# A change to a kernel

A Trainium2 kernel in raw Bass. Each change is traced through the code before it is run; then its result is given, and at the end why.

## The inputs

From the reference program:

~~~python
kernel_name = 'mk_lm_tower_d1_tok_ids1024_r4_6ead93'
~~~

The reference program's inputs, by name, type and shape:

~~~text
x: int32 [4, 1024]
L0_tok_emb_table: float32 [2000, 256]
L0_tok_Wq: float32 [4, 256, 64]
L0_tok_bq: float32 [4, 64]
L0_tok_Wk: float32 [4, 256, 64]
L0_tok_bk: float32 [4, 64]
L0_tok_Wv: float32 [4, 256, 64]
L0_tok_bv: float32 [4, 64]
L0_tok_Wf: float32 [256, 256]
L0_tok_bf: float32 [256]
L0_attn_Wq: float32 [256, 1024]
L0_attn_Wkv: float32 [256, 2048]
L0_attn_Wout: float32 [1024, 256]
L0_attn_b_out: float32 [256]
L0_attn_pos_emb: float32 [64, 64]
L0_ffn_router_w: float32 [8, 256]
L0_ffn_w1: float32 [8, 256, 1024]
L0_ffn_w2: float32 [8, 1024, 256]
~~~

## The kernel

This version passes the check below. Parts that the changes do not touch are left out, as marked.

~~~python
from contextlib import ExitStack
import concourse.bass as bass
from concourse import mybir
F32 = mybir.dt.float32
I32 = mybir.dt.int32
U32 = mybir.dt.uint32
ALU = mybir.AluOpType
ACT = mybir.ActivationFunctionType
AX = mybir.AxisListType.X
ds = bass.ds
P = 128
B, S, D = 4, 1024, 256
R = B * S
T = S // P
NT = R // P
KC = D // P
HB = 512
H1, DH = 4, 64
H2 = 16
NPAIR = B * H2 // 2
EPS = 1e-5
TMAX = DH
E, FF, TOPK = 8, 1024, 2
NR = R * TOPK
FC = FF // P
class Count:
    def __init__(self, eng, sem, base=0):
        self.eng, self.sem, self.base, self.n = eng, sem, base, 0
    def inc(self, instruction):
        self.n += 1
        instruction.then_inc(self.sem, 1)
    def link(self, instruction):
        self.inc(instruction)
        self.eng.wait_ge(self.sem, self.base + self.n)
def bcast(ap, shape):
    return ap.to_broadcast(shape)
# ... lines 37 to 49 left out
def token_stage(nc, keep, ids, emb, pos, wq, bq, wk, bk, wv, bv, wf, bf, b_out):
    with ExitStack() as ctx:
        def sb(name, shape, dt=F32):
            return ctx.enter_context(nc.sbuf_tensor(name, shape, dt))
        def sem(name):
            return ctx.enter_context(nc.semaphore(name))
# ... lines 56 to 73 left out
        work = [ctx.enter_context(nc.psum_tensor(f"work1_{i}", [P, HB], F32)) for i in range(2)]
        score = [ctx.enter_context(nc.psum_tensor(f"score1_{i}", [P, S], F32)) for i in range(2)]
        zp = ctx.enter_context(nc.psum_tensor("zp1", [P, S], F32))
# ... lines 77 to 91 left out
        n_act = sum(j[3] == "act" for j in jobs)
        n_dve = len(jobs) - n_act
        nb = len(work)
        def done_before(j, who):
            return sum(k[3] == who for k in jobs[:j])
        def first(name):
            return next(j for j, k in enumerate(jobs) if k[0] == name)
# ... lines 99 to 116 left out
        def _(pool):
            pool.wait_ge(s_ids, 16)
            for b in range(B):
                for t in range(b * T, (b + 1) * T):
                    pool.indirect_dma_start(rows[:, t, :], None, emb,
                                            bass.IndirectOffsetOnAxis(ap=ids_sb[:, t:t + 1], axis=0)).then_inc(s_gather, 16)
                pool.wait_ge(s_gather, 16 * (b + 1) * T)
                pool.sem_inc(s_batch, 1)
# ... lines 125 to 142 left out
                def head_max(h):
                    for t in range(T):
                        k = h * T + t
                        dve.wait_ge(s_score, b * H1 * T + k + 1)
                        nc.vector.reduce_max(mx[:, t:t + 1], score[k % 2][:, :], AX).then_inc(s_mx, 1)
                        dve.wait_ge(s_mx, b * H1 * T + k + 1)
                        nc.vector.tensor_scalar(nmx[:, h % 2, t:t + 1], mx[:, t:t + 1], -0.25, None, ALU.mult).then_inc(s_max, 1)
                def head_values(h):
                    dve.wait_ge(s_exp, b * H1 * T + (h + 1) * T)
                    dve_links.link(nc.vector.reciprocal(rsum[:, :], ssum[:, h % 2, :]))
                    nc.vector.tensor_tensor(
                        vs[:, h % 2, :, :], v[:, :, h * DH:(h + 1) * DH],
                        rsum[:, :].rearrange("p (t o) -> p t o", o=1).to_broadcast([P, T, DH]), ALU.mult).then_inc(s_vs, 1)
# ... lines 156 to 165 left out
                def norm(i, src, dst, done):
                    def root(last):
                        last.then_inc(s_var, 1)
                        dve.wait_ge(s_root, b * 3 + i + 1)
                    layernorm_rows(nc, dve_links.link, done, src, dst, T, stats, mv, rstd, root, lambda: nc.vector.tensor_copy(rstd[:, 0:1], stats[:, T - 1, 0:1]))
# ... lines 171 to 191 left out
                def empty(j, dst, func=ACT.Copy, **kw):
                    act.wait_ge(s_tr, b * n_act + done_before(j, "act") + 1)
                    nc.scalar.activation(dst, work[j % nb][:, :], func, **kw).then_inc(s_xT, 1)
# ... lines 195 to 218 left out
                def root(i):
                    act.wait_ge(s_var, b * 3 + i + 1)
                    nc.scalar.activation(rstd[:, :], mv[:, :, 1], ACT.Sqrt, bias=keep.eps[:, :]).then_inc(s_root, 1)
# ... lines 222 to 235 left out
                def bank(j):
                    k = j - nb
                    if k >= 0:
                        who = jobs[k][3]
                        pe.wait_ge(s_xT if who == "act" else s_v,
                                   b * (n_act if who == "act" else n_dve) + done_before(k, who) + 1)
                    return work[j % nb]
                def full(j, last):
                    last.then_inc(s_tr if jobs[j][3] == "act" else s_vp, 1)
                def transposes(j, src, c, h):
                    w = bank(j)
                    for i in range(4):
                        last = nc.tensor.transpose(w[:, i * P:(i + 1) * P],
                                                   src[:, 4 * h + i, c * P:(c + 1) * P], keep.ident[:, :])
                    full(j, last)
# ... lines 251 to 270 left out
                def scores(h, t):
                    k = h * T + t
                    if k >= 2:
                        pe.wait_ge(s_exp, b * H1 * T + k - 1)
                    for n in range(2):
                        last = nc.tensor.matmul(score[k % 2][:, n * HB:(n + 1) * HB], kT[:, h, t * P:(t + 1) * P],
                                                qT[:, h // 2, n * HB:(n + 1) * HB], start=True, stop=True)
                    last.then_inc(s_score, 1)
                def products(t):
                    for n in range(2):
                        for e in range(2):
                            last = nc.tensor.matmul(zp[e * DH:(e + 1) * DH, n * HB:(n + 1) * HB], vs[:, e, t, :],
                                                    probs[:, e, t, n * HB:(n + 1) * HB], start=(t == 0), stop=(t == T - 1))
                    last.then_inc(s_z, 1)
                def back(g):
                    pe.wait_ge(s_zc, b * 2 + g + 1)
                    for h in range(2):
                        j = first("back") + 2 * g + h
                        w = bank(j)
                        for i in range(4):
                            t = 4 * h + i
                            last = nc.tensor.transpose(w[:, i * P:(i + 1) * P], xT[:, g, t * P:(t + 1) * P], keep.ident[:, :])
                        full(j, last)
# ... lines 294 to 329 left out
PER, RISE = 5, 2
BLOCKS = (TMAX // RISE)
TAIL = BLOCKS * PER
BODY = S - TAIL
def hinge_blocks():
    out = []
    l = 1
    while True:
        a0 = next((a for a in range(BLOCKS) if 0.61 * PER * (a + 1) + 0.3 > RISE * a + l), BLOCKS)
        a1 = (TMAX - 1 - l) // RISE
        if a0 > a1:
            return out
        out.append((l, a0, a1 + 1))
        l += 1
HINGES = hinge_blocks()
N_RELU = 4
POOL = [n for n in range(1, 18) if n % 2]
N_POOL = len(POOL)
CHECK_AT = 2
GROUPS = T
RING = 4
NBANK = 6
SLOTS = 4
def cope_tables():
    import numpy as np
    low = RISE * (np.arange(TAIL) // PER)
    most = np.full(TAIL, 1e30, np.float32)
    for a in range(BLOCKS):
        covered = max((l for l, a0, a1 in HINGES if a0 <= a < a1), default=0)
        if RISE * a + covered < TMAX - 1:
            most[a * PER:(a + 1) * PER] = covered + 1
    return np.stack([(0.5 * (np.arange(TAIL) + 1) - low).astype(np.float32), most])
def cope_stage(nc, keep, a, saved):
    with ExitStack() as ctx:
        def sb(name, shape, dt=F32):
            return ctx.enter_context(nc.sbuf_tensor(name, shape, dt))
        def sem(name):
            return ctx.enter_context(nc.semaphore(name))
# ... lines 368 to 384 left out
        f = [sb(f"f{i}", [P, T, TAIL]) for i in range(2)]
        relu = [sb(f"relu{i}", [P, T * PER * max(a1 - a0 for l, a0, a1 in HINGES[i::N_RELU])]) for i in range(N_RELU)]
        pieces = sb("pieces", [P, T, TAIL])
        table = sb("table", [P, 2, TAIL])
# ... lines 389 to 392 left out
        slope, bend = sb("slope", [P, T, TMAX]), sb("bend", [P, T, TMAX])
# ... lines 394 to 397 left out
        bank = [ctx.enter_context(nc.psum_tensor(f"bank{i}", [P, HB], F32)) for i in range(NBANK)]
        pv = ctx.enter_context(nc.psum_tensor("pv", [P, S], F32))
# ... lines 400 to 406 left out
        s_part, s_padd, s_dadd = sem("hinge_for_pool"), sem("hinge_added_by_pool"), sem("hinge_added_by_dve")
# ... lines 408 to 412 left out
        def tail_jobs(s):
            return [("tail", s, i, "act") for i in range(3)] + [("ent", s, 0, "act")]
        def pair_jobs(s):
            return [[("pq", s, h, "act") for h in range(2)], [("pk", s, h, "act") for h in range(2)],
                    [("pv", s, h, "act") for h in range(2)], [("vtr", s, h, "act") for h in range(2)]]
        def body_jobs(m):
            first = [0, 2, 5, 8, 11, 14, 16, 16, 16]
            return range(first[m], first[m + 1])
# ... lines 421 to 443 left out
        def is_job(x):
            return x[0] != "PV"
        pro = [j for g in pro_plan for j in g]
        turn = [j for p in body_plan for g in p for j in g if is_job(j)]
        pad = -len(turn) % NBANK
        index = {}
        counts = {"act": 0, "dve": 0}
        last_of_bank = {}
        info = {}
        def place(part, jobs, first):
            n = {"act": 0, "dve": 0}
            pos = first
            for i, j in enumerate(jobs):
                n[j[3]] += 1
                info[(part, j)] = (pos % NBANK, n[j[3]], last_of_bank.get(pos % NBANK))
                last_of_bank[pos % NBANK] = (part, j)
                pos += 1
                if part == "turn" and i == len(jobs) // 2:
                    pos += pad
            return n
        n_pro = place("pro", pro, -len(pro))
        n_turn = place("turn", turn, 0)
        assert [j[3] for j in pro[-NBANK:]] == [j[3] for j in turn[-NBANK:]]
        class Place:
            def __init__(self, eng, part, it):
                self.eng, self.part, self.it = eng, part, it
            def at(self, who, n, part=None):
                part = part or self.part
                if part == "pro":
                    return n
                return n_pro[who] + self.it * n_turn[who] + n
            def job(self, j):
                return info[(self.part, j)]
            def head(self, sem, s, per, n):
                n += s * per + (per if sem in (s_pvm, s_es, s_copied, s_zero) else 0)
                assert n > 0
                self.eng.wait_ge(sem, n if self.part == "pro" else self.it * (SLOTS * per) + n)
        def pe_take(w, j):
            b, _, before = w.job(j)
            if before is None and w.part == "pro":
                return bank[b]
            part, prev = before
            who, n = prev[3], info[before][1]
            if part == w.part:
                w.eng.wait_ge(s_ra if who == "act" else s_rd, w.at(who, n))
            else:
                total = (n_pro if part == "pro" else n_turn)[who]
                w.eng.wait_ge(s_ra if who == "act" else s_rd, w.at(who, n - total))
            return bank[b]
        def pe_need(w, part, j):
            who, n = j[3], info[(part, j)][1]
            w.eng.wait_ge(s_ra if who == "act" else s_rd, w.at(who, n, part))
        def pe_job(w, j, b_of):
            kind, s, i, who = j
            ps = pe_take(w, j)
            if kind in ("pq", "pk", "pv"):
                x = ("pq", "pk", "pv").index(kind)
                for c in range(KC):
                    last = nc.tensor.matmul(ps[:, :], w_in[:, x, c, :], hT[:, c, ds(b_of * S + i * HB, HB)],
                                            start=(c == 0), stop=(c == KC - 1))
            elif kind == "vtr":
                pe_need(w, w.part, ("pv", s, 1, "act"))
                for n in range(4):
                    last = nc.tensor.transpose(ps[:, n * P:(n + 1) * P], vT[:, (4 * i + n) * P:(4 * i + n + 1) * P], ident[:, :])
            elif kind == "tail":
                for n, t in enumerate(range(3 * i, min(3 * i + 3, T))):
                    last = nc.tensor.matmul(ps[:, n * TAIL:(n + 1) * TAIL], q[s][:, t * P:(t + 1) * P], k[s][:, 0:TAIL],
                                            start=True, stop=True)
            elif kind == "ent":
                for t in range(T):
                    last = nc.tensor.matmul(ps[:, t * TMAX:(t + 1) * TMAX], q[s][:, t * P:(t + 1) * P], pos[:, :],
                                            start=True, stop=True)
            elif kind == "body":
                t, h = divmod(i, 2)
                last = nc.tensor.matmul(ps[:, 0:BODY // 2], q[s][:, t * P:(t + 1) * P],
                                        k[s][:, TAIL + h * (BODY // 2):TAIL + (h + 1) * (BODY // 2)], start=True, stop=True)
            elif kind == "row":
                for n in range(4):
                    last = nc.tensor.matmul(ps[DH:DH + 1, n * P:(n + 1) * P], shift[s % 2][:, 4 * i + n:4 * i + n + 1],
                                            ident[:, :], start=True, stop=True)
            elif kind == "tt":
                part, half = divmod(i, 2)
                c0, c1 = (0, P) if part == 0 else (P, TAIL)
                for n in range(4):
                    last = nc.tensor.transpose(ps[0:c1 - c0, n * P:(n + 1) * P], f[s % 2][:, 4 * half + n, c0:c1], ident[:, :])
            elif kind == "sT":
                m, h = divmod(i, 2)
                last = nc.tensor.matmul(ps[:, :], k[s][:, m * P:(m + 1) * P], q[s][:, h * HB:(h + 1) * HB], start=True, stop=True)
            elif kind == "sum":
                for t in range(T):
                    last = nc.tensor.matmul(ps[:, t:t + 1], esum[:, t * P:(t + 1) * P], one[:, :], start=True, stop=True)
            elif kind == "out":
                for n in range(2):
                    t = 2 * i + n
                    last = nc.tensor.matmul(ps[:, n * D:(n + 1) * D], prod[:, t * P:(t + 1) * P], wout[s][:, :], start=True, stop=True)
            last.then_inc(s_fa if who == "act" else s_fd, 1)
            return last
        block = ctx.enter_context(nc.Block())
        def pair_place(it, s):
            if s < 2:
                n = it * 2 + 1
            else:
                n = ((it + 1) % (NPAIR // 2)) * 2
            return n // (H2 // 2), n % (H2 // 2)
        @block.tensor
        def _(pe):
            pe.wait_ge(s_const, 16 * 3)
            pe.wait_ge(s_set, N_SET2)
            w = Place(pe, "pro", 0)
            for g in pro_plan:
                for j in g:
                    if j[0] == "pq" and j[2] == 0:
                        pe.wait_ge(s_w, 48)
                    if j[0] == "tail" and j[2] == 0:
                        pe_need(w, "pro", ("pk", 0, 1, "act"))
                    pe_job(w, j, 0)
            with pe.Fori(0, NPAIR // 2) as it:
                w = Place(pe, "turn", it)
                for s in range(SLOTS):
                    for gi, g in enumerate(body_plan[s]):
                        for j in g:
                            if j[0] == "PV":
                                p = j[2]
                                pe_need(w, "turn", ("sT", s, 4 * p + 3, "act") if p else ("tt", s, 3, "act"))
                                if p == 0:
                                    w.head(s_copied, s, 1, 0)
                                for h in range(2):
                                    for e in range(2):
                                        last = nc.tensor.matmul(pv[e * DH:(e + 1) * DH, h * HB:(h + 1) * HB], v[s][:, 2 * p + e, :],
                                                                ex[(2 * p + e) % RING][:, h * HB:(h + 1) * HB],
                                                                start=(p == 0), stop=(p == T // 2 - 1))
                                last.then_inc(s_pvm, 1)
                                continue
                            if j[0] == "row" and j[2] == 0:
                                w.head(s_m, s, 1, 1)
                            if j[0] == "tt" and j[2] == 0:
                                w.head(s_xt, s, 1, 1)
                            if j[0] == "sT" and j[2] == 2:
                                pe_need(w, "turn", ("row", s, 1, "act"))
                            if j[0] == "pq" and j[2] == 0:
                                pe.wait_ge(s_w, it * (2 * 48) + 48 * (2 + s // 2))
                            if j[0] == "tail" and j[2] == 0:
                                if s % 2 == 0:
                                    pe_need(w, "turn", ("pk", (s + 2) % SLOTS, 1, "act"))
                                w.head(s_zero, s, 1, 0)
                            if j[0] == "out" and j[2] == 0:
                                pe.wait_ge(s_wo, it * (2 * 64) + 64 * (1 + s // 2))
                            if j[0] == "sum":
                                w.head(s_es, s, T - 1, T - 1)
                                w.head(s_copied, s, 1, 1)
                            b_of = pe.snap(pair_place(it, s)[0]) if j[0] in ("pq", "pk", "pv") else 0
                            pe_job(w, j, b_of)
        def act_read(w, j):
            b, n, _ = w.job(j)
            w.eng.wait_ge(s_fa, w.at("act", n))
            return bank[b]
        def act_job(w, j):
            kind, s, i, _ = j
            ps = act_read(w, j)
            half = slice(i % 2 * HB, (i % 2 + 1) * HB)
            if kind in ("pq", "pk"):
                dst, scale = (q, 1.0) if kind == "pq" else (k, DH ** -0.5)
                for e in range(2):
                    last = nc.scalar.activation(dst[s + e][0:DH, half], ps[e * DH:(e + 1) * DH, :], ACT.Copy, scale=scale)
            elif kind == "pv":
                last = nc.scalar.activation(vT[:, half], ps[:, :], ACT.Copy)
            elif kind == "vtr":
                for e in range(2):
                    last = nc.scalar.activation(v[s + e][:, 4 * i:4 * i + 4, :],
                                                ps[:, :].rearrange("p (n d) -> p n d", n=4)[:, :, e * DH:(e + 1) * DH], ACT.Copy)
            elif kind == "tail":
                t0, t1 = 3 * i, min(3 * i + 3, T)
                src = ps[:, 0:(t1 - t0) * TAIL].rearrange("p (t c) -> p t c", t=t1 - t0)
                nc.scalar.activation(gate[:, t0:t1, :], src, ACT.Tanh, scale=0.5)
                last = nc.scalar.activation(f[s % 2][:, t0:t1, :], src, ACT.Copy)
            elif kind == "ent":
                last = nc.scalar.activation(ent[s % 2][:, :, :], ps[:, :].rearrange("p (t c) -> p t c", t=T), ACT.Copy)
            elif kind == "row":
                last = nc.scalar.activation(q[s][DH:DH + 1, half], ps[DH:DH + 1, :], ACT.Copy)
            elif kind == "tt":
                if i < 2:
                    last = nc.scalar.activation(ex[0][:, half], ps[:, :], ACT.Copy)
                else:
                    last = nc.scalar.activation(ex[1][0:TAIL - P, half], ps[0:TAIL - P, :], ACT.Copy)
            elif kind == "sT":
                m = i // 2
                last = nc.scalar.activation(ex[m % RING][:, half], ps[:, :], ACT.Exp)
            last.then_inc(s_ra, 1)
        def groups_of_hinges(m):
            cuts = [0, 0, 3, 6, 9, 13, 18, len(HINGES), len(HINGES)]
            return range(cuts[m], cuts[m + 1])
        N_PART = N_POOL + 1
        OWN = [n for n in range(1, len(HINGES)) if n not in POOL]
        N_DVE = len(OWN)
        def buffer_free(w, s, n):
            p, before = n - N_RELU, 0
            if p < 0:
                if w.part == "pro":
                    return
                before = 1
                p = max(x for x in range(len(HINGES)) if x % N_RELU == n % N_RELU)
            if p == 0:
                w.head(s_part, s - before, N_PART, 1)
            elif p in POOL:
                w.head(s_padd, s - before, N_POOL, POOL.index(p) + 1)
            else:
                w.head(s_dadd, s - before, N_DVE, OWN.index(p) + 1)
        def act_hinges(w, s, m):
            for n in groups_of_hinges(m):
                l, a0, a1 = HINGES[n]
                if n == 0:
                    w.head(s_p, s, 1, 1)
                buffer_free(w, s, n)
                cols = (a1 - a0) * PER
                nc.scalar.activation(relu[n % N_RELU][:, 0:T * cols].rearrange("p (t c) -> p t c", t=T),
                                     above[:, :, a0 * PER:a1 * PER], ACT.Relu, bias=keep.minus[:, l:l + 1]).then_inc(s_relu, 1)
        def act_check(w, s):
            w.head(s_over, s, 1, 1)
            w.head(s_gate, s, 1, 1)
            nc.scalar.activation(gate[:, :, :], above[:, :, :], ACT.Relu, scale=-1.0, accum_out=breach[:, s % 2, 0:1]).then_inc(s_seen, 1)
            w.head(s_seen, s, 3, 1)
            nc.scalar.activation(gate[:, :, :], over[:, :, :], ACT.Relu, accum_out=breach[:, s % 2, 1:2]).then_inc(s_seen, 1)
            w.head(s_seen, s, 3, 2)
            nc.scalar.activation(gate[:, :, 0], above[:, :, TAIL - 1], ACT.Relu, scale=-1.0, bias=lack[:, :],
                                 accum_out=breach[:, s % 2, 2:3]).then_inc(s_seen, 1)
        def ring_free(w, s, m):
            w.head(s_pvm, s, T // 2, (m - RING) // 2 + 1)
            w.head(s_es, s, T - 1, max(m - RING, 1) if m >= RING else m + 1 - RING)
        def tail_exp(w, s):
            w.head(s_m, s, 1, 1)
            for t in range(T):
                last = nc.scalar.activation(f[s % 2][:, t, :], f[s % 2][:, t, :], ACT.Exp, bias=nmax[s % 2][:, t:t + 1])
            last.then_inc(s_xt, 1)
        @block.scalar
        def _(act):
            act.wait_ge(s_set, N_SET2)
            w = Place(act, "pro", 0)
            for gi, g in enumerate(pro_plan):
                for j in g:
                    if j[3] == "act":
                        if j[0] == "tail" and j[1] == 1 and j[2] == 0:
                            act.wait_ge(s_gate, 1)
                            act.wait_ge(s_seen, 3)
                        act_job(w, j)
                if gi:
                    act_hinges(w, 0, gi - 1)
                if gi - 1 == CHECK_AT:
                    act_check(w, 0)
            tail_exp(w, 0)
            with act.Fori(0, NPAIR // 2) as it:
                w = Place(act, "turn", it)
                for s in range(SLOTS):
                    for gi, g in enumerate(body_plan[s]):
                        for j in g:
                            if j[0] == "PV" or j[3] != "act":
                                continue
                            if j[2] % 2 == 0 and (j[0] == "sT" or j[0] == "tt"):
                                ring_free(w, s, j[2] // 2)
                            if j[0] == "tail" and j[2] == 0:
                                act_hinges(w, s + 1, GROUPS - 2)
                            if j[0] == "tail" and j[2] == 0:
                                w.head(s_gate, s, 1, 2)
                                w.head(s_seen, s, 3, 6)
                            if j[0] == "tt" and j[2] == 2:
                                w.eng.wait_ge(s_ra, w.at("act", w.job(("sT", s, 3, "act"))[1]))
                            act_job(w, j)
                            if j[0] == "tail" and j[2] == 2:
                                w.head(s_pvm, s, T // 2, T // 2)
                                n = info[("turn", ("out", (s - 1) % SLOTS, 3, "dve"))][1]
                                act.wait_ge(s_rd, w.at("dve", n if s else n - n_turn["dve"]))
                                nc.scalar.activation(prod[:, :], pv[:, :], ACT.Copy).then_inc(s_copied, 1)
                        if gi != GROUPS - 2:
                            act_hinges(w, s + 1, gi)
                        if gi == CHECK_AT:
                            act_check(w, s + 1)
                    tail_exp(w, s + 1)
        def low_of(tab, a0, a1, l):
            first = RISE * a0 + l
            return tab[:, :, first:RISE * (a1 - 1) + l + 1:RISE].rearrange("p t (a o) -> p t a o", o=1)\
                .to_broadcast([P, T, a1 - a0, PER])
        def blocks(ap, a0, a1):
            return ap[:, :, a0 * PER:a1 * PER].rearrange("p t (a r) -> p t a r", r=PER)
        def dve_first(w, s, part, link):
            e = s % 2
            if part == 0:
                w.eng.wait_ge(s_ra, after_copy(w, s, ("tail", s % SLOTS, 2, "act")))
                if s:
                    w.head(s_seen, s, 3, 0)
                    w.head(s_over, s, 1, 0)
                link(nc.vector.tensor_tensor_scan(above[:, :, :].rearrange("p t c -> p (t c)"),
                                                  carry[:, :, :].rearrange("p t c -> p (t c)"),
                                                  gate[:, :, :].rearrange("p t c -> p (t c)"), 0.0, ALU.mult, ALU.add))
                nc.vector.scalar_tensor_tensor(above[:, :, :], above[:, :, :], 0.5,
                                               table[:, 0:1, :].to_broadcast([P, T, TAIL]), ALU.mult, ALU.add).then_inc(s_p, 1)
            else:
                w.head(s_p, s, 1, 1)
                w.head(s_prep, s, 3, 3)
                link(nc.vector.tensor_tensor(blocks(gate, 0, BLOCKS), blocks(above, 0, BLOCKS), low_of(slope, 0, BLOCKS, 0), ALU.mult))
                nc.vector.tensor_tensor(f[e][:, :, :], f[e][:, :, :], gate[:, :, :], ALU.add).then_inc(s_gate, 1)
                w.head(s_gate, s, 1, 1)
        N_FIRST = 2
        def after_copy(w, s, j):
            if w.part == "pro":
                return w.at("act", info[("pro", j)][1])
            return w.at("act", info[("turn", j)][1] - (n_turn["act"] if s == 1 else 0))
        def dve_hinges(w, s, m, link):
            for n in groups_of_hinges(m):
                l, a0, a1 = HINGES[n]
                cols = (a1 - a0) * PER
                w.head(s_relu, s, len(HINGES), n + 1)
                line = relu[n % N_RELU][:, 0:T * cols]
                by_block = line.rearrange("p (t a r) -> p t a r", t=T, r=PER)
                if n not in OWN:
                    nc.vector.tensor_tensor(by_block if n else blocks(pieces, a0, a1), by_block,
                                            low_of(bend, a0, a1, l), ALU.mult).then_inc(s_part, 1)
                else:
                    link(nc.vector.tensor_tensor(by_block, by_block, low_of(bend, a0, a1, l), ALU.mult))
                    nc.vector.tensor_tensor(f[s % 2][:, :, a0 * PER:a1 * PER], f[s % 2][:, :, a0 * PER:a1 * PER],
                                            line.rearrange("p (t c) -> p t c", t=T), ALU.add).then_inc(s_dadd, 1)
                    w.head(s_dadd, s, N_DVE, OWN.index(n) + 1)
        def dve_full(w, j):
            b, n, _ = w.job(j)
            w.eng.wait_ge(s_fd, w.at("dve", n))
            return bank[b]
        def dve_job(w, j, rows_at=None):
            kind, s, i, _ = j
            ps = dve_full(w, j)
            if kind == "body":
                t, h = divmod(i, 2)
                last = nc.vector.reduce_max(bmax[:, t, h:h + 1], ps[:, 0:BODY // 2], AX)
            elif kind == "sum":
                last = nc.vector.reciprocal(rcol[:, :], ps[:, 0:T])
            elif kind == "out":
                for n in range(2):
                    row = rows[:, ds(rows_at[n], 1), :].rearrange("p o d -> p (o d)")
                    last = nc.vector.scalar_tensor_tensor(row, ps[:, n * D:(n + 1) * D], rcol[:, 2 * i + n:2 * i + n + 1], row,
                                                          ALU.mult, ALU.add)
            last.then_inc(s_rd, 1)
        def dve_last(w, s, link):
            e = s % 2
            w.head(s_padd, s, N_POOL, N_POOL)
            link(nc.vector.tensor_tensor(f[e][:, :, :], f[e][:, :, :], pieces[:, :, :], ALU.add))
            w.head(s_seen, s, 3, 3)
            nc.vector.tensor_tensor(found[:, :], found[:, :], breach[:, e, :], ALU.add)
            link(nc.vector.tensor_reduce(tmax[:, :], f[e][:, :, :], AX, ALU.max))
            w.eng.wait_ge(s_rd, w.at("dve", w.job(("body", s % SLOTS, 2 * T - 1, "dve"))[1]))
            link(nc.vector.tensor_tensor(bm[:, :], bmax[:, :, 0], bmax[:, :, 1], ALU.max))
            link(nc.vector.tensor_tensor(bm[:, :], bm[:, :], ent[e][:, :, TMAX - 1], ALU.add))
            link(nc.vector.tensor_tensor(bm[:, :], bm[:, :], tmax[:, :], ALU.max))
            link(nc.vector.tensor_scalar(nmax[e][:, :], bm[:, :], -1.0, None, ALU.mult))
            nc.vector.tensor_tensor(shift[e][:, :], ent[e][:, :, TMAX - 1], bm[:, :], ALU.subtract).then_inc(s_m, 1)
        N_LAST = 6
        per_head = N_FIRST + N_DVE + N_LAST
        @block.vector
        def _(dve):
            for s in range(SLOTS):
                nc.vector.memset(q[s][DH:P, :], 0.0).then_inc(s_set, 1)
                nc.vector.memset(k[s][DH:P, :], 0.0).then_inc(s_ones, 1)
            for ap, val in ((one[:, :], 1.0), (zero[:, :], 0.0), (slope[:, :, TMAX - 1:TMAX], 0.0),
                            (found[:, :], 0.0), (pos[DH:P, :], 0.0),
                            (lack[:, :], float(TMAX - 1 - RISE * (BLOCKS - 1)))):
                nc.vector.memset(ap, val).then_inc(s_set, 1)
            nc.vector.memset(carry[:, :, :], 1.0).then_inc(s_ones, 1)
            dve.wait_ge(s_ones, SLOTS + 1)
            for s in range(SLOTS):
                nc.vector.memset(k[s][DH:DH + 1, :], 1.0).then_inc(s_set, 1)
            nc.vector.memset(carry[:, :, 0:1], 0.0).then_inc(s_set, 1)
            dve.wait_ge(s_const, 16 * 3)
            dve.wait_ge(s_set, N_SET2)
            w = Place(dve, "pro", 0)
            chain = Count(dve, s_c)
            for gi, g in enumerate(pro_plan):
                if gi:
                    for j in g:
                        if j[3] == "dve":
                            dve_job(w, j)
                    if gi <= 2:
                        dve_first(w, 0, gi - 1, chain.link)
                    dve_hinges(w, 0, gi - 1, chain.link)
            dve_last(w, 0, chain.link)
            dve_first(w, 1, 0, chain.link)
            assert chain.n == per_head + 1
            with dve.Fori(0, NPAIR // 2) as it:
                w = Place(dve, "turn", it)
                for s in range(SLOTS):
                    chain = Count(dve, s_c, it * (SLOTS * per_head) + (s + 1) * per_head + 1)
                    for gi, g in enumerate(body_plan[s]):
                        for j in g:
                            if j[0] == "body":
                                dve_job(w, j)
                        if gi == 0:
                            dve_first(w, s + 1, 1, chain.link)
                        dve_hinges(w, s + 1, gi, chain.link)
                        if gi == GROUPS - 2:
                            dve_last(w, s + 1, chain.link)
                    dve_first(w, s + 2, 0, chain.link)
                    if s == 0:
                        dve.wait_ge(s_saved, 16)
                    for j in body_plan[s][-1]:
                        if j[0] == "sum":
                            dve_job(w, j)
                            w.eng.wait_ge(s_rd, w.at("dve", w.job(j)[1]))
                        elif j[0] == "out":
                            dve_job(w, j, [dve.snap(((it * 2 + s // 2) // (H2 // 2)) * T + 2 * j[2] + n) for n in range(2)])
            nc.vector.tensor_reduce(keep.excess[:, :], found[:, :], AX, ALU.max).then_inc(s_rev, 1)
            dve.wait_ge(s_rev, 1)
        @block.gpsimd
        def _(pool):
            def prepare(w, s):
                e = s % 2
                w.eng.wait_ge(s_ra, after_copy(w, s, ("ent", s % SLOTS, 0, "act")))
                if w.part == "turn":
                    w.head(s_dadd, s, N_DVE, 0)
                nc.gpsimd.tensor_tensor(slope[:, :, 0:TMAX - 1], ent[e][:, :, 1:TMAX], ent[e][:, :, 0:TMAX - 1],
                                        ALU.subtract).then_inc(s_prep, 1)
                w.head(s_prep, s, 3, 1)
                nc.gpsimd.tensor_tensor(bend[:, :, 1:TMAX], slope[:, :, 1:TMAX], slope[:, :, 0:TMAX - 1],
                                        ALU.subtract).then_inc(s_prep, 1)
                w.head(s_prep, s, 3, 2)
                nc.gpsimd.tensor_tensor(blocks(f[e], 0, BLOCKS), blocks(f[e], 0, BLOCKS), low_of(ent[e], 0, BLOCKS, 0),
                                        ALU.add).then_inc(s_prep, 1)
            def pool_hinges(w, s):
                w.head(s_p, s, 1, 1)
                if w.part == "turn":
                    w.head(s_seen, s, 3, 0)
                nc.gpsimd.tensor_tensor(over[:, :, :], above[:, :, :], table[:, 1:2, :].to_broadcast([P, T, TAIL]),
                                        ALU.subtract).then_inc(s_over, 1)
                for m in range(GROUPS):
                    for n in groups_of_hinges(m):
                        if n not in POOL:
                            continue
                        l, a0, a1 = HINGES[n]
                        i = POOL.index(n)
                        w.head(s_part, s, N_PART, i + 2)
                        if i:
                            w.head(s_padd, s, N_POOL, i)
                        cols = slice(a0 * PER, a1 * PER)
                        nc.gpsimd.tensor_tensor(pieces[:, :, cols], pieces[:, :, cols],
                                                relu[n % N_RELU][:, 0:T * (a1 - a0) * PER].rearrange("p (t c) -> p t c", t=T),
                                                ALU.add).then_inc(s_padd, 1)
                    if m and w.part == "turn":
                        add_exp(w, s - 1, m)
            def add_exp(w, s, m):
                w.eng.wait_ge(s_ra, w.at("act", info[("turn", ("tt", s, 3, "act") if m == 1 else ("sT", s, 2 * m + 1, "act"))][1]))
                if m == 1:
                    n = info[("turn", ("sum", (s - 1) % SLOTS, 0, "dve"))][1]
                    w.eng.wait_ge(s_rd, w.at("dve", n if s else n - n_turn["dve"]))
                    nc.gpsimd.tensor_tensor(esum[:, :], ex[0][:, :], ex[1][:, :], ALU.add).then_inc(s_es, 1)
                else:
                    w.head(s_es, s, T - 1, m - 1)
                    nc.gpsimd.tensor_tensor(esum[:, :], esum[:, :], ex[m % RING][:, :], ALU.add).then_inc(s_es, 1)
            pool.wait_ge(s_set, N_SET2)
            pool.wait_ge(s_const, 16 * 3)
            pool.sem_inc(s_zero, 1)
            pool.sem_inc(s_copied, 1)
            pool.sem_inc(s_pvm, T // 2)
            pool.sem_inc(s_es, T - 1)
            prepare(Place(pool, "pro", 0), 0)
            pool_hinges(Place(pool, "pro", 0), 0)
            with pool.Fori(0, NPAIR // 2) as it:
                w = Place(pool, "turn", it)
                for s in range(SLOTS):
                    prepare(w, s + 1)
                    pool_hinges(w, s + 1)
                    pool.wait_ge(s_ra, w.at("act", info[("turn", ("sT", s, 2 * T - 1, "act"))][1]))
                    w.head(s_es, s, T - 1, T - 1)
                    z = zero[DH:DH + 1, 0:1].to_broadcast([1, S])
                    nc.gpsimd.tensor_tensor(q[s][DH:DH + 1, :], z, z, ALU.add).then_inc(s_zero, 1)
                    w.head(s_zero, s, 1, 1)
        def weights_used(s):
            if s == 2:
                return info[("turn", ("pv", 2, 1, "act"))][1]
            return info[("pro", ("pv", 0, 1, "act"))][1] - n_pro["act"]
        @block.sync
        def _(sp):
            sp.dma_start(saved.rearrange("(t p) d -> p t d", p=P), rows[:, :, :]).then_inc(s_saved, 16)
            sp.dma_start(pos[0:DH, :], a["L0_attn_pos_emb"]).then_inc(s_const, 16)
            sp.dma_start(table[:, :, :].rearrange("p a c -> p (a c)"), a["tables"].rearrange("a c -> (a c)").partition_broadcast(P)).then_inc(s_const, 16)
            sp.dma_start(keep.minus[:, :], a["minus"].partition_broadcast(P)).then_inc(s_const, 16)
            wq_r = a["L0_attn_Wq"].rearrange("(c p) n -> p c n", p=P)
            wkv_r = a["L0_attn_Wkv"].rearrange("(c p) n -> p c n", p=P)
            def pair_weights(col):
                for x, src, c in ((0, wq_r, col), (1, wkv_r, col), (2, wkv_r, col + H2 * DH)):
                    sp.dma_start(w_in[:, x, :, :], src[:, :, ds(c, P)]).then_inc(s_w, 16)
            def out_weights(even, odd, s):
                for e, at in enumerate((even, odd)):
                    for half in (slice(0, DH), slice(DH, P)):
                        sp.dma_start(wout[s + e][half, :], a["L0_attn_Wout"][ds(at, DH), :]).then_inc(s_wo, 16)
            pair_weights(0)
            out_weights(0, DH, 0)
            with sp.Fori(0, NPAIR // 2) as it:
                w = Place(sp, "turn", it)
                for s in (0, 2):
                    _, hp = pair_place(it, s)
                    col, odd = sp.snap(hp * P), sp.snap(hp * P + DH)
                    sp.wait_ge(s_ra, w.at("act", weights_used(s)))
                    pair_weights(col)
                    sp.wait_ge(s_ra, w.at("act", info[("turn", ("row", s, 1, "act"))][1]))
                    out_weights(col, odd, (s + 2) % SLOTS)
            sp.wait_ge(s_saved, 16)
            sp.wait_ge(s_wo, 64 * (NPAIR + 1))
            sp.wait_ge(s_w, 48 * (NPAIR + 1))
N_SET2 = 2 * SLOTS + 6 + 1
def verdict_stage(nc, keep):
    with ExitStack() as ctx:
        line = ctx.enter_context(nc.psum_tensor("line", [1, P], F32))
        low = ctx.enter_context(nc.sbuf_tensor("lowest", [1, 2], F32))
        s_line, s_low, s_is, s_flag = (ctx.enter_context(nc.semaphore(x)) for x in
                                       ("breach_in_line", "lowest_found", "breach_judged", "flag_set"))
        block = ctx.enter_context(nc.Block())
        @block.tensor
        def _(pe):
            nc.tensor.matmul(line[:, :], keep.excess[:, :], keep.ident[:, :], start=True, stop=True).then_inc(s_line, 1)
        @block.vector
        def _(dve):
            dve.wait_ge(s_line, 1)
            nc.vector.tensor_reduce(low[:, 0:1], line[:, :], AX, ALU.max).then_inc(s_low, 1)
            dve.wait_ge(s_low, 1)
            nc.vector.tensor_scalar(low[:, 1:2], low[:, 0:1], 0.0, None, ALU.is_gt).then_inc(s_is, 1)
            dve.wait_ge(s_is, 1)
            nc.vector.tensor_copy(keep.flag[:, :], low[:, 1:2]).then_inc(s_flag, 1)
            dve.wait_ge(s_flag, 1)
def general_cope_stage(nc, keep, a, saved):
    with ExitStack() as ctx:
        def sb(name, shape, dt=F32):
            return ctx.enter_context(nc.sbuf_tensor(name, shape, dt))
        def sem(name):
            return ctx.enter_context(nc.semaphore(name))
        rows, hT, ident = keep.rows, keep.hT, keep.ident
        w_in, wout = sb("gw_in", [P, 3, KC, P]), sb("gwout", [P, D])
        pos, number = sb("gpos", [DH, TMAX]), sb("gnumber", [P, TMAX])
        q, k = [sb(f"gq{e}", [DH, S]) for e in range(2)], [sb(f"gk{e}", [DH, S]) for e in range(2)]
        vT, v = sb("gvT", [P, S]), sb("gv", [P, T, P])
        qt, ent, slope = sb("gqt", [DH, P]), sb("gent", [P, TMAX]), sb("gslope", [P, TMAX])
        gate, p, f, part, ones = (sb(n, [P, S]) for n in ("ggate", "gp", "gf", "gpart", "gones"))
        prob, probT = sb("gprob", [P, S]), sb("gprobT", [P, T, P])
        top, ntop, total, recip = (sb(n, [P, 1]) for n in ("gtop", "gntop", "gtotal", "grecip"))
        o, oT = sb("go", [P, P]), sb("goT", [P, P])
        bank = [ctx.enter_context(nc.psum_tensor(f"gbank{i}", [P, HB], F32)) for i in range(8)]
        s_const, s_w, s_set = sem("g_consts_in"), sem("g_weights_in"), sem("g_set")
        s_pj, s_pjc, s_vt, s_vc = sem("g_projected"), sem("g_qkv_copied"), sem("g_v_turned"), sem("g_v_copied")
        s_qt, s_sc, s_cp, s_f, s_c = sem("g_q_tile"), sem("g_scores"), sem("g_scores_copied"), sem("g_max"), sem("g_dve_chain")
        s_ex, s_nr, s_tp, s_tc = sem("g_exp"), sem("g_normalised"), sem("g_probs_turned"), sem("g_probsT_copied")
        s_o, s_oc, s_at, s_ac = sem("g_product"), sem("g_product_copied"), sem("g_product_turned"), sem("g_productT_copied")
        s_y, s_add = sem("g_out"), sem("g_added")
        block = ctx.enter_context(nc.Block())
        PB = H2 // 2
        CHAIN = 5 + 3 * (TMAX - 1) + 3
        @block.sync
        def _(sp):
            flag = sp.value_load(keep.flag[0:1, 0:1], min_val=0, max_val=1)
            with sp.If(flag == 1):
                sp.dma_start(pos[:, :], a["L0_attn_pos_emb"]).then_inc(s_const, 16)
                sp.dma_start(number[:, :], a["number"].partition_broadcast(P)).then_inc(s_const, 16)
                sp.dma_start(rows[:, :, :], saved.rearrange("(t p) d -> p t d", p=P)).then_inc(s_const, 16)
                wq_r = a["L0_attn_Wq"].rearrange("(c p) n -> p c n", p=P)
                wkv_r = a["L0_attn_Wkv"].rearrange("(c p) n -> p c n", p=P)
                with sp.Fori(0, B) as b:
                    with sp.Fori(0, PB) as hp:
                        col = sp.snap(hp * P)
                        colv = sp.snap(hp * P + H2 * DH)
                        sp.wait_ge(s_add, (b * PB + hp) * T)
                        sp.dma_start(w_in[:, 0, :, :], wq_r[:, :, ds(col, P)]).then_inc(s_w, 16)
# ... lines 1007 to 1139 left out
def route_stage(nc, keep, a, xp):
    with ExitStack() as ctx:
        def sb(name, shape, dt=F32):
            return ctx.enter_context(nc.sbuf_tensor(name, shape, dt))
        def sem(name):
            return ctx.enter_context(nc.semaphore(name))
# ... lines 1146 to 1158 left out
        before, total = sb("before", [P, NT, E]), sb("total", [P, NT, E])
# ... lines 1160 to 1165 left out
        work = [ctx.enter_context(nc.psum_tensor(f"work3_{i}", [P, HB], F32)) for i in range(4)]
        plog = ctx.enter_context(nc.psum_tensor("plog", [P, HB], F32))
        pcount = [ctx.enter_context(nc.psum_tensor(f"pcount{i}", [P, HB], F32)) for i in range(2)]
# ... lines 1169 to 1174 left out
        def _(sp):
            with nc.allow_non_contiguous_dma(reason="the router's weights, transposed: 8 KB"):
                for c in range(KC):
                    sp.dma_start(rw[:, c, :], a["L0_ffn_router_w"][:, c * P:(c + 1) * P].rearrange("e p -> p e")).then_inc(s_in, 16)
# ... lines 1179 to 1201 left out
                def root(last):
                    last.then_inc(s_var, 1)
                    dve.wait_ge(s_root, b + 1)
# ... lines 1205 to 1248 left out
        def _(act):
            with act.Fori(0, B) as b:
                act.wait_ge(s_var, b + 1)
                nc.scalar.activation(rstd[:, :], mv[:, :, 1], ACT.Sqrt, bias=keep.eps[:, :]).then_inc(s_root, 1)
                for i in range(4):
                    c, h = divmod(i, 2)
                    act.wait_ge(s_tr, b * 4 + i + 1)
                    nc.scalar.activation(nT[:, c, h * HB:(h + 1) * HB], work[i][:, :], ACT.Copy).then_inc(s_nT, 1)
                act.wait_ge(s_e, b + 1)
                nc.scalar.activation(ratio[:, :], diff[:, :], ACT.Exp).then_inc(s_ed, 1)
# ... lines 1259 to 1282 left out
def expert_stage(nc, keep, a, xp, yp):
    with ExitStack() as ctx:
        def sb(name, shape, dt=F32):
            return ctx.enter_context(nc.sbuf_tensor(name, shape, dt))
        def sem(name):
            return ctx.enter_context(nc.semaphore(name))
        CR = NR // E
        CT = CR // P
# ... lines 1291 to 1296 left out
        pt = [ctx.enter_context(nc.psum_tensor(f"pt{i}", [P, HB], F32)) for i in range(2)]
        ph = [ctx.enter_context(nc.psum_tensor(f"ph{i}", [P, HB], F32)) for i in range(3)]
        py = [ctx.enter_context(nc.psum_tensor(f"py{i}", [P, HB], F32)) for i in range(3)]
# ... lines 1300 to 1302 left out
        NH, NY = FC * CR // HB, CT // 2
# ... lines 1304 to 1308 left out
            def load(e, i):
                at = slice(e, e + 1) if isinstance(e, int) else ds(e, 1)
                sp.dma_start(x[i][:, :, :], xv[at].rearrange("o p t d -> p (o t) d")).then_inc(s_in[i], 16)
                sp.dma_start(w1[i][:, :, :], a["L0_ffn_w1"][at].rearrange("o (c p) f -> p (o c) f", p=P)).then_inc(s_in[i], 16)
                sp.dma_start(w2[i][:, :, :], a["L0_ffn_w2"][at].rearrange("o (c p) f -> p (o c) f", p=P)).then_inc(s_in[i], 16)
# ... lines 1314 to 1321 left out
        def _(pool):
            with pool.Fori(0, E // 2) as it:
                for i in range(2):
                    e = pool.snap(it * 2 + i)
                    pool.wait_ge(s_ys, it * (2 * NY) + (i + 1) * NY)
                    pool.dma_start(yv[ds(e, 1)].rearrange("o p t d -> p (o t) d"), y[i][:, :, :]).then_inc(s_out, 16)
            pool.wait_ge(s_out, 16 * E)
# ... lines 1329 to 1358 left out
        def _(act):
            with act.Fori(0, E // 2) as it:
                for i in range(2):
                    nh, ny = it * (2 * NH) + i * NH, it * (2 * NY) + i * NY
                    act.wait_ge(s_y, ny)
                    for j in range(NH):
                        f, h = divmod(j, CR // HB)
                        act.wait_ge(s_h, nh + j + 1)
                        nc.scalar.activation(hT[:, f, h * HB:(h + 1) * HB], ph[j % 3][:, :], ACT.Gelu).then_inc(s_g, 1)
        @block.vector
        def _(dve):
            with dve.Fori(0, E // 2) as it:
                for i in range(2):
                    nx, ny = it * 8 + i * 4, it * (2 * NY) + i * NY
                    for j in range(4):
                        c, h = divmod(j, 2)
                        dve.wait_ge(s_tr, nx + j + 1)
                        nc.vector.tensor_copy(xT[:, c, h * HB:(h + 1) * HB], pt[j % 2][:, :]).then_inc(s_xT, 1)
                    dve.wait_ge(s_out, it * 32 + max(i - 1, 0) * 16)
                    for j in range(NY):
                        dve.wait_ge(s_y, ny + j + 1)
                        nc.vector.tensor_copy(y[i][:, 2 * j:2 * j + 2, :], py[j % 3][:, :].rearrange("p (k d) -> p k d", k=2)).then_inc(s_ys, 1)
def combine_stage(nc, keep, yp, out):
    with ExitStack() as ctx:
        RG = 6
        got = [ctx.enter_context(nc.sbuf_tensor(f"got{i}", [P, TOPK, D], F32)) for i in range(RG)]
        s_got = [ctx.enter_context(nc.semaphore(f"gathered{i}")) for i in range(RG)]
        s_sum, s_first, s_out = (ctx.enter_context(nc.semaphore(x)) for x in ("summed", "first_added", "out_written"))
        block = ctx.enter_context(nc.Block())
        @block.gpsimd
        def _(pool):
            for t in range(NT):
                if t >= RG:
                    pool.wait_ge(s_sum, t - RG + 1)
                for i in range(TOPK):
                    pool.indirect_dma_start(got[t % RG][:, i, :], None, yp,
                                            bass.IndirectOffsetOnAxis(ap=keep.place[:, i, t:t + 1], axis=0)).then_inc(s_got[t % RG], 16)
        @block.vector
        def _(dve):
            for t in range(NT):
                dve.wait_ge(s_got[t % RG], 32 * (t // RG + 1))
                row = keep.rows[:, t, :]
                nc.vector.scalar_tensor_tensor(row, got[t % RG][:, 0, :], keep.weight[:, 0, t:t + 1], row, ALU.mult, ALU.add).then_inc(s_first, 1)
                dve.wait_ge(s_first, t + 1)
                nc.vector.scalar_tensor_tensor(row, got[t % RG][:, 1, :], keep.weight[:, 1, t:t + 1], row, ALU.mult, ALU.add).then_inc(s_sum, 1)
        @block.sync
        def _(sp):
            for t in range(0, NT, 4):
                sp.wait_ge(s_sum, t + 4)
                sp.dma_start(out[t * P:(t + 4) * P, :].rearrange("(t p) d -> p t d", p=P), keep.rows[:, t:t + 4, :]).then_inc(s_out, 16)
            sp.wait_ge(s_out, 16 * (NT // 4))
class Keep:
    pass
def program(nc, a, out, dbg=None):
    with ExitStack() as ctx:
        def sb(name, shape, dt=F32):
            return ctx.enter_context(nc.sbuf_tensor(name, shape, dt))
# ... lines 1416 to 1422 left out
        with nc.sbuf_tensor("hT", [P, KC, R], F32) as keep.hT:
# ... lines 1424 to 1427 left out
            saved = nc.dram_tensor("saved_rows", [R, D], F32, kind="Internal").ap()
# ... lines 1429 to 1432 left out
            if dbg:
                with nc.semaphore("dbgs") as s, nc.Block() as block:
                    @block.sync
                    def _(sp):
                        sp.dma_start(dbg["acc"].rearrange("(t p) d -> p t d", p=P), keep.rows[:, :, :]).then_inc(s, 16)
                        sp.dma_start(dbg["ex"], keep.excess[:, :]).then_inc(s, 16)
                        sp.dma_start(dbg["hT"], keep.hT[:, :, :]).then_inc(s, 16)
                        sp.wait_ge(s, 48)
        keep.place = sb("place", [P, TOPK, NT], I32)
        keep.weight = sb("weight", [P, TOPK, NT])
        xp = nc.dram_tensor("sorted_rows", [NR, D], F32, kind="Internal").ap()
        yp = nc.dram_tensor("sorted_results", [NR, D], F32, kind="Internal").ap()
# ... lines 1445 to 1447 left out
FORCE = 0
def constants(nc, keep):
    with nc.semaphore("zeros_set") as s_zero, nc.semaphore("const_set") as s_set, nc.Block() as block:
        @block.gpsimd
        def _(pool):
            nc.gpsimd.memset(keep.ident[:, :], 0.0).then_inc(s_zero, 1)
            nc.gpsimd.memset(keep.eps[:, :], EPS).then_inc(s_zero, 1)
            pool.wait_ge(s_zero, 2)
            nc.gpsimd.affine_select(out=keep.ident[:, :], in_=keep.ident[:, :], compare_op=ALU.not_equal, fill=1.0,
                                    base=0, pattern=[[-1, P]], channel_multiplier=1).then_inc(s_set, 1)
            pool.wait_ge(s_set, 1)
DEBUG = False
def kernel(**inputs):
# ... lines 1461 to 1478 left out
    for name, v in arrays.items():
        feed[f"in_{name}"] = v
        aps[name] = nc.dram_tensor(f"in_{name}", v.shape, I32 if v.dtype.kind == "i" else F32, kind="ExternalInput").ap()
    out = nc.dram_tensor("out_rows", [R, D], F32, kind="ExternalOutput").ap()
    dbg = None
    if DEBUG:
        dbg = {"rows": nc.dram_tensor("dbg_rows", [R, D], F32, kind="ExternalOutput").ap(),
               "hT": nc.dram_tensor("dbg_hT", [P, KC, R], F32, kind="ExternalOutput").ap(),
               "ex": nc.dram_tensor("dbg_ex", [P, 1], F32, kind="ExternalOutput").ap(),
               "acc": nc.dram_tensor("dbg_acc", [R, D], F32, kind="ExternalOutput").ap()}
# ... lines 1489 to 1492 left out
~~~

## The check

Each version is built for the chip and then run in the instruction-level simulator with its race detector on. The run must end, and the outputs must be finite and agree with the reference within bounds. A version can fail by a data race, a semaphore race, a deadlock, NaN or inf, wrong values, a read of memory that it has not written, or a refusal by the build. The simulator fills memory that was never written with NaN and refuses most reads of bytes that still belong to an earlier tile. The race detector takes semaphore waits and drains, with what follows from them, as order. Queue order serves between TensorE's matmuls and transposes, except in the row-tile case below; on another engine it does not order a compute instruction's write after an earlier compute instruction's read, whatever the distance. It also counts as data races, when nothing orders them, two engines on one PSUM bank and 32-partition quadrant, reads included; two matmuls from different row tiles of one tiling mode into one bank and quadrant; and two Pool instructions in which different Q7 cores both read or both write the same 16 partitions, the cores being counted from each operand's start partition. A wait on an engine's compute instruction covers its earlier compute instructions. Most reads of SBUF or PSUM bytes last written under another tensor's name are refused, padding included.

## Change 1, to the kernel above

~~~diff
--- before.py
+++ after.py
@@ -630,7 +630,7 @@
                 last = nc.scalar.activation(ex[m % RING][:, half], ps[:, :], ACT.Exp)
             last.then_inc(s_ra, 1)
         def groups_of_hinges(m):
-            cuts = [0, 0, 3, 6, 9, 13, 18, len(HINGES), len(HINGES)]
+            cuts = [0, 3, 5, 8, 11, 15, 19, len(HINGES), len(HINGES)]
             return range(cuts[m], cuts[m + 1])
         N_PART = N_POOL + 1
         OWN = [n for n in range(1, len(HINGES)) if n not in POOL]
~~~

### Trace

1. The single hunk replaces `cuts` in `groups_of_hinges`: old groups were {}, 0-2, 3-5, 6-8, 9-12, 13-17, 18-end, {}. New groups are 0-2, 3-4, 5-7, 8-10, 11-14, 15-18, 19-end, {}. Users are `act_hinges`, `dve_hinges` and `pool_hinges`. Touched buffers include `relu[0..3]`, `pieces`, `bend`, `f`, and the semaphores `s_relu`, `s_part`, `s_padd`, `s_dadd`.

2. Coverage. With BLOCKS = 32, a0 is the first a with 1.05a > l - 3.35, and a1 = (63 - l)//2. At l = 23, a0 = 19 and a1 = 20. At l = 24, a0 = 20 and a1 = 19, so the list ends with len(HINGES) = 23. The new cuts cover 0..22 once, in order, so totals N_PART = 10, N_POOL = 9 and N_DVE = 13 stay valid (even 2..18 is 9, plus 19, 20, 21, 22). Also `chain.n == per_head + 1` keeps its count, since `link` is called once per OWN hinge.

3. Relu ring. Could ACT block within a group? `buffer_free` for n waits for n - 4. Group 4 is 11-14: n = 14 needs 10, in group 3. Group 5 is 15-18: n = 15 needs 11, a Pool add in group 4. Group 6 is 19-22: n = 22 needs 18, in group 5. No group exceeds four hinges, so ACT always waits for work of an earlier group.

4. Loop body, group 0. DVE at gi = 0 runs `dve_first(w, s + 1, 1, chain.link)` and then `dve_hinges(w, s + 1, gi, chain.link)`. The first contains `w.head(s_prep, s, 3, 3)`, so `bend` and the Pool add into `f[e]` are finished before hinge 0. ACT's hinge 0 waits `w.head(s_p, s, 1, 1)`, whose increment comes from `dve_first(w, s + 2, 0, ...)` of the slot before, or from the prologue for head 1. The reused relu[0] waits for hinge 20 of the previous head through `s_dadd`. The steady loop orders group 0.

5. Pool against the exp ring. `add_exp(w, s - 1, m)` follows Pool group m, which needs DVE group m and ACT group m. `ring_free` for m >= 4 asks `s_es` only up to m - 4 of the current slot, from earlier Pool groups. Moving hinges one place earlier creates no cycle in the printed lines; `body_plan` itself is left out.

6. Prologue, ACT. At gi = 1 ACT now runs `act_hinges(w, 0, 0)`: hinge 0 waits s_p >= 1, and hinges 1 and 2 follow. For n < 4 `buffer_free` returns. The reads of `above` follow `s_p`, issued by DVE's `dve_first(w, 0, 0)` at gi = 1. DVE issues that before its own hinges, so no deadlock arises here.

7. Prologue, DVE. The code is `if gi <= 2: dve_first(w, 0, gi - 1, chain.link)`, then `dve_hinges(w, 0, gi - 1, chain.link)`. At gi = 1 only part 0 has run: a wait on `s_ra`, the scan, and the write of `above`. The `s_prep` wait is in part 1, at gi = 2. Before the change group 0 was empty, so hinge 0 came at gi = 2 after part 1. Does anything else cover `bend` now?

8. Hinge 0 reads `low_of(bend, a0, a1, l)` after only `w.head(s_relu, s, len(HINGES), n + 1)`, value 1. That increment comes from ACT, which waited on `s_p` (DVE) and earlier on PE and `s_set`. Pool writes `bend` in `prepare` with `s_prep` value 2, and its only consumers are Pool itself and DVE part 1. ACT's `s_over` wait is in `act_check`, at gi = 3. ACT's `s_gate` waits are in that check too, and beside `act.wait_ge(s_seen, 3)`, after it. The start-up Pool increments precede `prepare`. No wait orders Pool's `bend` write before DVE's read.

9. Hinge 2 is OWN and in group 0: DVE executes `f[s % 2] + line` into `f[0]`. Pool's third `prepare` instruction reads and writes `f[0]` under s_prep = 3. Is it covered through Pool's hinge 1? Pool's hinge 1 follows `prepare`, but hinge 2 in the prologue has n - 4 < 0 and no `s_padd` wait. A second unordered pair therefore exists, read-modify-write on both sides.

10. Slot placement of the prologue "ent" job is in a left-out plan, so it is not known whether Pool finishes `bend` in time. If it is late, `bend` would be read before it is written; if early, the values may be right. Neither case supplies an order.

11. Ranking: the missing `s_prep` order on `bend` in the prologue is met first and is present on every schedule, with `f[0]` next. An unwritten read depends on timing. The forecast is a data race between Pool's `prepare` and DVE's first hinges of head 0.

Verdict before the run: it fails with a data race (chance of passing: 4 in 100).

### Result

The version failed with a data race.

~~~text
RaceCondition: Single-core race (core 0)
READ(bend) without proper synchronization with prior op WRITE(bend) which is Pool instruction #43, but this READ is only synchronized with Pool instructions through #40.
Prior Instruction I-5481 :  PL TensorTensor wait:S[entries_prepared]>=1 out=[dt.float32@bend_set+1:[[512, 128], [64, 8], [1, 63]]] in=[dt.float32@slope_set+1:[[512, 128], [64, 8], [1, 63]], dt.float32@slope_set:[[512, 128], [64, 8], [1, 63]]] op=AluOpType.subtract  update:S[entries_prepared]++1
Current Instruction I-4025 : DVE TensorTensor wait:S[relu_ready]>=1 out=[dt.float32@pieces_set:[[1280, 128], [1, 1280]]] in=[dt.float32@relu0_set:[[1280, 128], [1, 1280]], dt.float32@bend_set+1:[[512, 128], [2, 256], [0, 5]]] op=AluOpType.mult  update:S[hinge_for_pool]++1
~~~

## Trying a fix

Steps 7 to 9 found this fault. READ(bend) is DVE's prologue hinge 0, waiting `relu_ready` >= 1. The prior WRITE(bend), Pool #43, is `prepare`'s second subtract. DVE's order reaches only Pool #40. Deferring DVE's group 0 behind part 1 also protects `f[0]`.

~~~diff
--- before.py
+++ after.py
@@ -820,5 +820,8 @@
                     if gi <= 2:
                         dve_first(w, 0, gi - 1, chain.link)
-                    dve_hinges(w, 0, gi - 1, chain.link)
+                    if gi == 2:
+                        dve_hinges(w, 0, 0, chain.link)
+                    if gi > 1:
+                        dve_hinges(w, 0, gi - 1, chain.link)
             dve_last(w, 0, chain.link)
             dve_first(w, 1, 0, chain.link)
~~~

At gi = 2, part 1 waits for `s_prep` 3 before groups 0 and 1 run, covering `bend` and `f[0]`. Each hinge still runs once, so the counts hold. The new risk is ACT's hinge 4, which waits at gi = 2 for hinge 0's `s_part`. If the left-out prologue plan put "ent" later, this would deadlock; it is likely earlier. The loop body keeps its order, so a pass is likely. Chance of passing: 89 in 100.

The patched version passed the check.

The pass confirms that groups 0 and 1 fit behind part 1 at `gi` = 2; the patched version was not run on a chip. The patch cures both pairs. It gives up DVE's earlier group 0 in the prologue, while ACT and the loop keep the new cuts. The forecast's place for "ent" was a guess. A `w.head(s_prep, s, 3, 3)` before hinge 0 is another place.

## Why change 1 failed

The rule comes from the message, and the Trainium skill's architecture page agrees: engines synchronise only through semaphores, and unsynchronised access to the same memory is a real hazard. Before the change, the empty group 0 put hinge 0 in the trip `gi` = 2, behind part 1's `s_prep` wait. A chip could multiply by stale or unfinished `bend`; how often is not run.

The trace in hindsight. The forecast before the run was right, by the true cause: steps 7 and 8 decided it.

Step 5 is false where it says `ring_free` "asks `s_es` only up to m - 4": the code takes `max(m - RING, 1)`, so m = 4 asks for 1, not 0. That value comes from Pool group 1, so the step's point about earlier groups survives. The step also says too much where Pool group m "needs DVE group m and ACT group m": under the new cuts groups 6 and 7 hold no Pool hinge, so Pool has no hinge wait there. That removes waits and adds none. Its no-cycle claim leans on the left-out `body_plan`.

The second pair, on `f[0]` in step 9, was not reported, since the run stopped at `bend`. The patched version does not have it, because the wait for `s_prep` at 3 covers Pool's third `prepare` instruction. On step 10's doubt, the message lists the write of `bend` as the prior operation and reports no unwritten read. That settles the simulated schedule only.

To carry over. When work moves into an earlier trip of a software pipeline, check the prologue separately from the loop: list which cross-engine waits the moved reads and writes relied on, and whether they still run first there.
